# A change to a kernel

A Trainium2 kernel in raw Bass. Each change is traced through the code before it is run; then its result is given, and at the end why.

## The inputs

From the reference program:

~~~python
kernel_name = 'mk_flamingo_gated_d2_seqx_r8_8509d0'
~~~

The reference program's inputs, by name, type and shape:

~~~text
x: float32 [4, 512, 128]
ctx_1024: float32 [4, 77, 128]
itok_BxS_8_8191: int32 [4, 512]
itok_BxS2_1_8191: int32 [4, 77]
mask_BxSxS2_if1: int32 [4, 512, 77]
g_xattn: float32 [2]
g_ffn: float32 [2]
L0_xattn_Wq: float32 [128, 128]
L0_xattn_Wk: float32 [128, 128]
L0_xattn_Wv: float32 [128, 128]
L0_xattn_Wo: float32 [128, 128]
L0_xattn_bo: float32 [128]
L0_ffn_w_router: float32 [128, 8]
L0_ffn_w1: float32 [8, 128, 512]
L0_ffn_b1: float32 [8, 512]
L0_ffn_w2: float32 [8, 512, 128]
L0_ffn_b2: float32 [8, 128]
L1_xattn_W_q: float32 [128, 128]
L1_xattn_W_k: float32 [128, 128]
L1_xattn_W_v: float32 [128, 128]
L1_xattn_W_o: float32 [128, 128]
L1_ffn_gate_w: float32 [8, 128]
L1_ffn_w1: float32 [512, 8, 128]
L1_ffn_b1: float32 [8, 512]
L1_ffn_w2: float32 [128, 8, 512]
L1_ffn_b2: float32 [8, 128]
~~~

## The kernel

This version passes the check below. Parts that the changes do not touch are left out, as marked.

~~~python
from contextlib import ExitStack
import numpy as np
import concourse.bass as bass
from concourse import mybir
F32, F32R, BF16 = mybir.dt.float32, mybir.dt.float32r, mybir.dt.bfloat16
I32, U32 = mybir.dt.int32, mybir.dt.uint32
ALU, ACT, AX = mybir.AluOpType, mybir.ActivationFunctionType, mybir.AxisListType
B, Q, KV, D, H, HD = 4, 512, 77, 128, 16, 8
E, F, TOPK = 8, 512, 2
P = 128
LAYERS = 2
NT = B * Q // P
# ... lines 13 to 18 stand in the diff
CH = PW // NC3
FC = F // P
BW = FC + D
SLOTS = B * Q * TOPK // P + E - 1
PAIRS = NT * TOPK
RING = 8
HEAD, TAIL = 4, 3
ROUNDS = (SLOTS - HEAD - TAIL) // RING
BIG = 1e30
HUGE = 3e38
LN_EPS = 1e-5
C_ID, C_LO = 0, 128
C_HI = 256
C_TRI = C_HI + SLOTS
C_TK = C_TRI + P
C_P = C_TK + PAIRS
C_HM = C_P + 1
C_NEG = C_HM + JH
# ... lines 37 to 43 stand in the diff
def constant_table():
    c = np.zeros((P, C_END), np.float32)
    p = np.arange(P)
    c[:, C_ID:C_ID + P] = np.eye(P)
    c[:, C_LO:C_LO + P] = np.arange(P)
    c[:, C_HI:C_HI + SLOTS] = np.arange(SLOTS)
# ... lines 50 to 54 left out
    for j in range(JH):
        c[:96, C_HM + j] = (p[:96] % 32) // HD == j
    ratio = 2.0 ** (-8.0 / H)
    slope = np.array([ratio ** i for i in range(1, H + 1)], np.float32)
    high = (((slope.view(np.uint32) + 0x800) >> 12) << 12).astype(np.uint32).view(np.float32)
    for r, part in ((2, high), (3, slope - high), (4, high), (5, slope - high)):
        c[96 + r, C_NEG:C_NEG + H] = -part
    c[98:100, C_QA] = 1.0
    c[100:102, C_QA + 1] = 1.0
    c[96:98, C_QA + 2] = 1.0
    c[:H, C_SL] = slope
    for layer in range(LAYERS):
# ... lines 67 to 77 stand in the diff
    c[:, C_LE:C_LE + E * E] = (e[None, :] <= e[:, None]).reshape(1, -1)
    return c
def build(nc, x, ctxT, attnw, bo, gates, posq, posk, mask, router, w1, w2, b1, b2, consts, out):
    ctx = ExitStack()
    with ctx:
        def sb(name, shape, dt=F32):
            return ctx.enter_context(nc.sbuf_tensor(name, shape, dt))
        made = {}
        def sem(name):
            if name not in made:
                made[name] = ctx.enter_context(nc.semaphore(name))
            return made[name]
        cst = sb("cst", [P, C_END])
        aw = sb("aw", [P, LAYERS, 4, D])
        wq3 = sb("wq3", [P, LAYERS, G, 3, 32])
        rw = sb("rw", [P, LAYERS, E])
        X = sb("X", [P, NT, D])
        XM = sb("XM", [P, NT, D])
        xnT = sb("xnT", [P, 2, Q])
# ... lines 97 to 104 stand in the diff
        W1 = sb("W1", [P, E * F])
        W2 = sb("W2", [P, E * FC * D])
        BB = sb("BB", [P, E * BW])
        scratch = sb("scratch", [P, 4004])
        tgbo = sb("tgbo", [P, D])
        gt = sb("gt", [P, 4])
        tg = sb("tg", [P, 4])
# ... lines 112 to 127 stand in the diff
        hb = arenaB[:, 256:1280].rearrange("p (n f) -> p n f", n=2)
        ge = arenaB[:, 1280:3328].rearrange("p (n f) -> p n f", n=4)
        Yb = arenaB[:, 3328:3840].rearrange("p (n d) -> p n d", n=4)
        cmp1 = arenaA[:, 0:1024].rearrange("p (t e f) -> p t e f", t=NT, e=E)
        cmp2 = arenaA[:, 1024:2048].rearrange("p (t e f) -> p t e f", t=NT, e=E)
        ohlo = arenaA[:, 2048:4096].bitcast(BF16).rearrange("p (n c) -> p n c", n=PAIRS)
        ohhi = arenaA[:, 4096:4096 + PAIRS * SLOTS // 2].bitcast(BF16).rearrange("p (n c) -> p n c", n=PAIRS)
        ohpt = arenaA[:, 4736:4736 + PAIRS * SLOTS].bitcast(BF16).rearrange("p (n c) -> p n c", n=PAIRS)
        Yin = arenaA[:, 0:4096].rearrange("p (k t d) -> p k t d", k=TOPK, t=NT)
        posi = W1[96:128, 0:2048].bitcast(I32)
        posf = W1[96:128, 2048:4096]
        posh = W2[96:128, 0:2048].bitcast(F32R)
        KR = [W2[0:96, 1232 * l:1232 * l + 1232].bitcast(F32R) for l in range(LAYERS)]
        Vs = [W2[0:KV, 2464 + 512 * l:2464 + 512 * l + 512] for l in range(LAYERS)]
        mski = scratch[:, 0:NT * KV].bitcast(I32)
        ctxs = scratch[:, 1232:1232 + B * KV]
        kpi = scratch[0:H, 1540:1540 + B * KV].bitcast(I32)
        kpf = scratch[0:H, 1848:1848 + B * KV]
        kph = scratch[0:H, 2156:2156 + B * KV].bitcast(F32R)
        kpl = scratch[0:H, 2464:2464 + B * KV].bitcast(F32R)
        mcnt = scratch[:, 2772:2772 + NT * KV]
        wk3 = misc[:, 0:LAYERS * 3 * D].rearrange("p (l g a c) -> p l g a c", l=LAYERS, g=G, a=3)
        w3 = (wq3, wk3)
        qh32, ql32 = misc[:, 0:Q], misc[:, Q:2 * Q]
        L, rank, ex, tmpE = (qh32[:, 128 * i:128 * i + 128].rearrange("p (t e) -> p t e", e=E) for i in range(4))
        M = ql32[:, 0:256].rearrange("p (k t e) -> p k t e", k=TOPK, e=E)
        n16 = ql32[:, 256:384].rearrange("p (e t) -> p e t", e=E)
        slot = ql32[:, 384:416].rearrange("p (t k) -> p t k", k=TOPK)
        slotb = ql32[:, 416:480].rearrange("p (a n) -> p a n", a=2)
# ... lines 157 to 169 stand in the diff
        def bank(n):
            return PS[:, 512 * n:512 * n + 512]
        xnd = [nc.dram_tensor(f"xnd{l}", (B * Q, D), F32, kind="Internal").ap() for l in range(LAYERS)]
        yd = [nc.dram_tensor(f"yd{l}", (TOPK * B * Q, D), F32, kind="Internal").ap() for l in range(LAYERS)]
        def k_banks(l):
            return PS[:, 2048 * l:2048 * l + 2048].rearrange("p (g c) -> p g c", g=G)[:, :, 0:B * KV]
        def k_heads(engine, j):
            src, dst = KR[0].bitcast(F32).rearrange("p (n k) -> p n k", k=KV), kaug[0:96, 0, :, j, :]
            only = cst[0:96, C_HM + j:C_HM + j + 1]
            if engine is nc.scalar:
                return nc.scalar.activation(dst, src, ACT.Copy, scale=only)
# ... lines 181 to 186 stand in the diff
            return (SLOTS - j + 3) // 4
        ident = cst[:, C_ID:C_ID + P]
        x_v = x.rearrange("(t p) d -> p t d", p=P)
# ... lines 190 to 192 left out
        def _(sp):
            sp.dma_start(scratch[:, 1232:1232 + B * KV], ctxT).then_inc(sem("ctx_in"), 16)
            sp.dma_start(aw[:, 0], attnw[:, 0]).then_inc(sem("aw_in0"), 16)
            for b in range(B):
                sp.dma_start(X[:, TPB * b:TPB * b + TPB, :], x_v[:, TPB * b:TPB * b + TPB, :])\
                  .then_inc(sem(f"x_in{b}"), 16)
            sp.dma_start(aw[:, 1], attnw[:, 1]).then_inc(sem("aw_in1"), 16)
            sp.dma_start(mski, mask.rearrange("(t p) k -> p t k", p=P)).then_inc(sem("mask_in"), 16)
            sp.dma_start(rw[:, :, :], router).then_inc(sem("rw_in"), 16)
            def spread_v(l):
                sp.wait_ge(sem("v_ready"), l + 1)
                sp.wait_ge(sem("vbd_zero"), 1)
                for j in range(JH):
                    k = 0
                    while k < KV:
                        n, r = divmod(KV * j + k, CH)
                        m = min(CH - r, KV - k)
                        src = Vs[l][k:k + m, :].rearrange("k (b g j d) -> k (b g) j d", b=B, g=G, j=JH)
                        sp.dma_start(vbd[r:r + m, l, n, :, HD * j:HD * j + HD], src[:, :, j, :])\
                          .then_inc(sem(f"vbd_in{l}"), 16)
                        k += m
            def positions(b):
# ... lines 215 to 220 left out
                sp.dma_start(qaug[96:128, b % 2, :, :].bitcast(F32),
                             pos[96:128, Q * b:Q * b + Q].bitcast(F32).unsqueeze(1).to_broadcast([32, G, Q]))\
# ... lines 223 to 226 left out
            sp.wait_ge(sem("kconst_ready"), G)
            for h in range(H):
                g, j = divmod(h, JH)
                for r, src in enumerate((kph, kpl)):
                    dst = kaug[96 + r:97 + r, 1, B * g:B * g + B, j, :].bitcast(F32)
                    sp.dma_start(dst, src[h:h + 1, :].bitcast(F32).rearrange("p (b k) -> p b k", b=B))\
                      .then_inc(sem("kbias_in"), 16)
            def expert_weights(l):
# ... lines 235 to 238 left out
                sp.dma_start(biases[:, :, FC:BW], b2[l:l + 1].to_broadcast([P, E, D])).then_inc(sem(f"ew_in{l}"), 16)
            for l in range(LAYERS):
                if l == 0:
                    sp.wait_ge(sem("pos_ready"), 1)
                    sp.wait_ge(sem("kaug_ready"), 1)
                    sp.wait_ge(sem("kaug_ready1"), JH)
# ... lines 245 to 250 left out
                for b in range(B):
                    sp.wait_ge(sem(f"xm_ready{l}"), b + 1)
                    sp.dma_start(xnd[l].rearrange("(t p) d -> p t d", p=P)[:, TPB * b:TPB * b + TPB, :],
                                 XM[:, TPB * b:TPB * b + TPB, :]).then_inc(sem(f"xnd_in{l}"), 16)
# ... lines 255 to 266 left out
            for b in range(B):
                sp.wait_ge(sem("x_done1"), b + 1)
                sp.dma_start(out_v[:, TPB * b:TPB * b + TPB, :], X[:, TPB * b:TPB * b + TPB, :])\
# ... lines 270 to 272 left out
        def _(pool):
            chain = [0]
            def link(ins):
                chain[0] += 1
                ins.then_inc(sem("pool_chain"), 1)
# ... lines 278 to 288 stand in the diff
                pool.tensor_tensor(X[:, TPB * b:TPB * b + TPB, :], X[:, TPB * b:TPB * b + TPB, :],
                                   tgbo[:, :].unsqueeze(1).to_broadcast([P, TPB, D]), ALU.add)\
                    .then_inc(sem("xb_ready0"), 1)
# ... lines 292 to 294 left out
            link(pool.tensor_scalar(tgbo[:, :], tgbo[:, :], tg[:, 0:1], None, ALU.mult))
            biased(0)
            biased(1)
            neg = cst[96:128, C_NEG:C_NEG + H].rearrange("p (g j) -> p g j", g=G)
            kc = kaug[96:128, 1, :, :, :].rearrange("p (g b) j k -> p g b j k", g=G)
            for g in range(G):
                pool.tensor_copy(kc[:, g], neg[:, g, :].unsqueeze(1).unsqueeze(3).to_broadcast([32, B, JH, KV]))\
# ... lines 302 to 305 left out
            link(pool.tensor_scalar(kpf, kpf, cst[0:H, C_SL:C_SL + 1], None, ALU.mult))
# ... lines 307 to 310 left out
            for j in range(JH):
                pool.tensor_scalar(kaug[0:96, 1, :, j, :],
                                          KR[1].bitcast(F32).rearrange("p (n k) -> p n k", k=KV),
                                   cst[0:96, C_HM + j:C_HM + j + 1], None, ALU.mult)\
# ... lines 315 to 321 left out
            link(pool.tensor_scalar(posf, posf, cst[96:128, C_QA + 1:C_QA + 2],
                                    cst[96:128, C_QA + 2:C_QA + 3], ALU.mult, ALU.add))
            link(pool.tensor_scalar(posh, posh.bitcast(F32), cst[96:128, C_QA:C_QA + 1], None, ALU.mult))
            pool.tensor_tensor(pos[96:128, :], posh.bitcast(F32), posf, ALU.add).then_inc(sem("pos_ready"), 1)
# ... lines 326 to 328 left out
            pool.tensor_scalar(maskb[:, :, :], mcnt.rearrange("p (t k) -> p t k", t=NT), -BIG, None, ALU.mult)\
# ... lines 330 to 332 left out
            for l in range(LAYERS):
                if l:
                    pool.wait_ge(sem("y_ready0"), SLOTS)
# ... lines 336 to 339 left out
                    for b in range(B):
                        pool.wait_ge(sem("xn_ready1"), b + 1)
                        pool.wait_ge(sem("mask_ready"), 1)
                        pool.tensor_tensor(X[:, TPB * b:TPB * b + TPB, :], X[:, TPB * b:TPB * b + TPB, :],
                                           nanrow[:, TPB * b:TPB * b + TPB].unsqueeze(2).to_broadcast([P, TPB, D]),
                                           ALU.add).then_inc(sem("xb_ready1"), 1)
                        apart("xb_ready1", b + 1)
                def gather(s):
                    pool.indirect_dma_start(GX[:, s % RING, :], None, xnd[l],
                                            bass.IndirectOffsetOnAxis(ap=gidx[:, s:s + 1], axis=0))\
# ... lines 350 to 356 stand in the diff
                    if s + RING < SLOTS:
                        pool.wait_ge(sem(f"xT_ps{l}"), s + 1)
                        gather(s + RING)
# ... lines 360 to 364 left out
        def _(act):
            act.dma_start(cst[:, :], consts).then_inc(sem("cst_in"), 16)
            act.dma_start(gt[:, :], gates.to_broadcast([P, 4])).then_inc(sem("gt_in"), 16)
            act.dma_start(tgbo[:, :], bo.to_broadcast([P, D])).then_inc(sem("bo_in"), 16)
            act.dma_start(kpi, posk.to_broadcast([H, B * KV])).then_inc(sem("kpos_in"), 16)
            act.dma_start(posi, posq.to_broadcast([32, B * Q])).then_inc(sem("qpos_in"), 16)
            def triple(l, w):
                act.activation(w3[w][:, l], aw[:, l, w, :].rearrange("p (g c) -> p g c", g=G).unsqueeze(2)
                               .to_broadcast([P, G, 3, 32]), ACT.Copy).then_inc(sem("w3_ready"), 1)
# ... lines 374 to 377 left out
            act.activation(tg[:, :], gt[:, :], ACT.Tanh).then_inc(sem("tg_ready"), 1)
            def k_high(l):
                act.wait_ge(sem("k_ps"), l + 1)
                act.activation(KR[l].rearrange("p (g c) -> p g c", g=G), k_banks(l)[0:96], ACT.Copy,
                               scale=HD ** -0.5).then_inc(sem("kh_ready"), 1)
            def v_copy(l):
                act.wait_ge(sem("v_ps"), l + 1)
                act.activation(Vs[l], bank(4 + l)[0:KV, :], ACT.Copy).then_inc(sem("v_ready"), 1)
            def xnT_copy(l, b):
                act.wait_ge(sem(f"xt_ps{l}"), b + 1)
                act.activation(xnT[:, b % 2, :], bank(7), ACT.Copy).then_inc(sem(f"xt_ready{l}"), 1)
            def q_high(l, b, g):
                act.wait_ge(sem(f"q_ps{l}"), q_count(b, g))
                if g is None:
                    if l:
                        act.wait_ge(sem("s_ps0"), 2 * NT)
                    act.activation(qaug[0:96, 0, :, :], PS[0:96, 0:G * 512].rearrange("p (g c) -> p g c", g=G),
                                   ACT.Copy).then_inc(sem(f"qhi_ready{l}"), 1)
                    return
# ... lines 397 to 402 stand in the diff
                    act.wait_ge(sem("aw_in1"), 16)
                    triple(1, 1)
                    triple(1, 0)
# ... lines 406 to 408 left out
                    for j in (2, 3):
                        k_heads(act, j).then_inc(sem("kaug_a"), 1)
                xnT_copy(l, 0)
# ... lines 412 to 417 stand in the diff
                        n = 2 * t + hf
                        act.wait_ge(sem(f"sub{l}"), n + 1)
                        if t >= 2:
# ... lines 421 to 441 stand in the diff
                    if b >= 2:
                        act.wait_ge(sem(f"lg_ps{l}"), b - 1)
                    act.activation(xnT[:, b % 2, :], bank(b), ACT.Copy).then_inc(sem(f"xmt_ready{l}"), 1)
                act.wait_ge(sem(f"lsub{l}"), 1)
                act.activation(ex, tmpE, ACT.Exp).then_inc(sem(f"lexp{l}"), 1)
            def experts(l):
# ... lines 448 to 453 left out
                def w1_copy(s, c):
# ... lines 455 to 457 left out
                    act.activation(W1s[:, c % 4, :], W1[:, bass.ds(e, F)], ACT.Copy)\
# ... lines 459 to 471 left out
                for s in range(SLOTS - TAIL, SLOTS):
                    gelu(s, s)
            for l in range(LAYERS):
# ... lines 475 to 478 left out
        def _(pe):
# ... lines 480 to 492 left out
            reader = {}
            def take_bank7(l):
                if l in reader:
                    pe.wait_ge(sem(reader[l][0]), reader[l][1])
            def xn_turn(l, b):
                pe.wait_ge(sem(f"xn_ready{l}"), b + 1)
                take_bank7(l)
                for i in range(TPB):
                    last = pe.transpose(bank(7)[:, P * i:P * i + P], XM[:, TPB * b + i, :], ident)
                last.then_inc(sem(f"xt_ps{l}"), 1)
                reader[l] = (f"xt_ready{l}", b + 1)
            def q_product(l, b, g):
                pe.wait_ge(sem(f"xt_ready{l}"), b + 1)
                if b:
                    take_bank7(l)
                    reader[l] = (f"qlo_ready{l}", q_count(b, g))
                for h in (range(G) if b == 0 else (g,)):
                    last = pe.matmul(bank(h if b == 0 else 7)[0:96, :], three(l, 0, h), xnT[:, b % 2, :],
                                     start=True, stop=True)
                last.then_inc(sem(f"q_ps{l}"), 1)
            def scores(l, t):
                b = t // TPB
                if t == 0:
# ... lines 516 to 518 left out
                    else:
                        pe.wait_ge(sem("kaug_ready1"), JH)
                        pe.wait_ge(sem("kbias_in"), 16 * 2 * H)
                        pe.wait_ge(sem("maskb_ready"), 1)
                        pe.wait_ge(sem("identb_ready"), 1)
                if t % TPB == 0:
                    pe.wait_ge(sem(f"qlo_ready{l}"), q_count(b, G - 1))
# ... lines 526 to 528 left out
                for hf in range(2):
# ... lines 530 to 532 left out
                    for g in (2 * hf, 2 * hf + 1):
                        at = P * (t % TPB)
                        rhs = kaug[0:K, l, B * g + b, :, :].rearrange("p j k -> p (j k)")
                        last = pe.matmul(bank(g)[:, 0:GK], qaug[0:K, b % 2, g, at:at + P], rhs,
                                         start=True, stop=(l == 0))
                        if l:
                            last = pe.matmul(bank(g)[:, 0:GK].rearrange("p (j k) -> p j k", j=JH), identb[:, :],
                                             maskb[:, t, :].unsqueeze(1).to_broadcast([P, JH, KV]),
                                             start=False, stop=True)
                    last.then_inc(sem(f"s_ps{l}"), 1)
            def turn(l, t):
                for g in range(G):
                    m = G * t + g
                    if g % 2 == 0:
                        pe.wait_ge(sem(f"exp{l}"), 2 * t + g // 2 + 1)
                    if t == 0 and g == 0:
                        pe.wait_ge(sem(f"pad_ready{l}"), 1)
                    if m >= 2:
                        pe.wait_ge(sem(f"pt_ready{l}"), m - 1)
                    for c in range(NC3):
# ... lines 553 to 581 stand in the diff
                    k_product(0)
                    pe.wait_ge(sem("aw_in0"), 16)
                    v_product(0)
                    pe.wait_ge(sem("aw_in1"), 16)
                    v_product(1)
                xn_turn(l, 0)
# ... lines 588 to 590 left out
                q_product(l, 0, None)
                if l == 0:
                    pe.wait_ge(sem("v_ready"), 2)
# ... lines 594 to 619 stand in the diff
                    for i in range(TPB):
                        last = pe.transpose(bank(b)[:, P * i:P * i + P], XM[:, TPB * b + i, :], ident)
# ... lines 622 to 628 stand in the diff
                        t = TPB * b + i
                        last = pe.matmul(bank(7)[:, E * t:E * t + E], xnT[:, b % 2, P * i:P * i + P],
                                         rw[:, l, :], start=True, stop=True)
# ... lines 632 to 636 left out
                place = bank(6)[:, 0:(NT + 1) * E]
                pe.matmul(place[:, 0:NT * E], trib[:, :], Ab[:, :, :].rearrange("p t e -> p (t e)"),
                          start=True, stop=False, skip_group_check=True)
                for t in range(NT):
                    n = NT - t
                    last = pe.matmul(place[:, E * (t + 1):].rearrange("p (t e) -> p t e", e=E), onesb[:, :],
                                     Ab[:, t, :].unsqueeze(1).to_broadcast([P, n, E]),
# ... lines 644 to 646 left out
                for n in range(PAIRS):
                    last = pe.matmul(bank(5)[:, 0:2 * SLOTS], ohlo[:, n, :], ohpt[:, n, :],
                                     start=(n == 0), stop=(n == PAIRS - 1))
                last.then_inc(sem(f"inv_ps{l}"), 1)
            def experts(l):
                pe.wait_ge(sem(f"xof_ready{l}"), 1)
                pe.wait_ge(sem(f"ew_in{l}"), 16 * 4)
                at = {}
                def load_expert(s, c):
                    at[c] = pe.value_load(xofi[0:1, 0, bass.ds(s, 1)], min_val=0, max_val=(E - 1) * F)
                def x_turn(s, c, i):
# ... lines 658 to 660 left out
                    pe.transpose(bank(c % 2)[:, 0:P], GX[:, c % RING, :], ident).then_inc(sem(f"xT_ps{l}"), 1)
# ... lines 662 to 670 left out
                def down(s, c):
# ... lines 672 to 674 left out
                    for n in range(FC):
                        last = pe.matmul(bank(6 + c % 2)[:, 0:D], ge[:, c % 4, P * n:P * n + P],
                                         W2[:, bass.ds(at[c] + n * D, D)], start=(n == 0), stop=(n == FC - 1))
# ... lines 678 to 692 left out
                for s in range(SLOTS - TAIL, SLOTS):
                    load_expert(s, s)
                    if s + 2 < SLOTS:
                        up(s + 2, s + 2)
                    down(s, s)
            for l in range(LAYERS):
# ... lines 699 to 704 left out
        def _(dve):
            chain = [0]
            def link(ins):
# ... lines 708 to 741 stand in the diff
                dve.scalar_tensor_tensor(out=low, in0=k_banks(l)[32:64], scalar=HD ** -0.5,
                                         in1=low.bitcast(F32), op0=ALU.mult, op1=ALU.subtract)\
                   .then_inc(sem("kl_ready"), 1)
            def q_low(l, b, g):
                dve.wait_ge(sem(f"qhi_ready{l}"), q_count(b, g))
                if g is None:
                    low, ps = qaug[64:96, 0, :, :], PS[64:96, 0:G * 512].rearrange("p (g c) -> p g c", g=G)
                else:
                    low, ps = qaug[64:96, b % 2, g, :], bank(7)[64:96, :]
                dve.tensor_tensor(low, ps, low.bitcast(F32), ALU.subtract).then_inc(sem(f"qlo_ready{l}"), 1)
            def soft(l, t):
                ready = []
                for hf in range(2):
                    dve.wait_ge(sem(f"s_ps{l}"), 2 * t + hf + 1)
                    s = PS[:, 1024 * hf:1024 * hf + 1024].rearrange("p (g c) -> p g c", g=2)[:, :, 0:GK]\
                        .rearrange("p g (j k) -> p g j k", j=JH)
                    m = mx[:, hf, :].rearrange("p (g j) -> p g j", g=2)
                    dve.tensor_reduce(m, s, AX.X, ALU.max).then_inc(sem("dve_chain"), 1)
                    chain[0] += 1
                    ready.append((s, m, chain[0]))
                for hf, (s, m, count) in enumerate(ready):
                    dve.wait_ge(sem("dve_chain"), count)
                    if t >= 1:
                        dve.wait_ge(sem(f"exp{l}"), 2 * t + hf - 1)
# ... lines 766 to 791 stand in the diff
                    for j in (0, 1):
                        last = k_heads(nc.vector, j)
                    last.then_inc(sem("kaug_ready"), 1)
# ... lines 795 to 821 stand in the diff
                full = [P, NT, E, E]
                other = L.unsqueeze(2).to_broadcast(full)
                own = L.unsqueeze(3).to_broadcast(full)
                dve.tensor_tensor(cmp1, other, own, ALU.is_equal)
                link(dve.tensor_reduce(small[:, 0, :], L, AX.X, ALU.max))
                dve.tensor_tensor(cmp1, cmp1, cst[:, C_LT:C_LT + E * E].rearrange("p (e f) -> p e f", e=E)
                                  .unsqueeze(1).to_broadcast(full), ALU.mult)
                dve.tensor_tensor(tmpE, L, small[:, 0, :].unsqueeze(2).to_broadcast([P, NT, E]),
                                  ALU.subtract).then_inc(sem(f"lsub{l}"), 1)
                link(dve.tensor_tensor(cmp2, other, own, ALU.is_gt))
                link(dve.tensor_tensor(cmp1, cmp1, cmp2, ALU.add))
                link(dve.tensor_reduce(rank, cmp1, AX.X, ALU.add))
# ... lines 834 to 838 left out
                link(dve.tensor_reduce(small[:, 1, :], ex, AX.X, ALU.add))
                link(dve.reciprocal(small[:, 2, :], small[:, 1, :]))
                link(dve.tensor_scalar(small[:, 2, :], small[:, 2, :], tg[:, 2 + l:3 + l], None, ALU.mult))
                for k in range(TOPK):
                    link(dve.tensor_tensor(tmpE, ex, M[:, k, :, :], ALU.mult))
                    link(dve.tensor_reduce(small[:, 3, :], tmpE, AX.X, ALU.add))
                    link(dve.tensor_tensor(wk[:, k, :], small[:, 3, :], small[:, 2, :], ALU.mult))
                dve.wait_ge(sem(f"place_ps{l}"), 1)
                place = bank(6)[:, 0:NT * E].rearrange("p (t e) -> p t e", e=E)
                count = bank(6)[:, NT * E:(NT + 1) * E]
                link(dve.tensor_copy(tbl[:, 0, :], count))
                link(dve.tensor_tensor(n16, tbl[:, 0, :].unsqueeze(2).to_broadcast([P, E, NT]),
                                       cst[:, C_J:C_J + NT].unsqueeze(1).to_broadcast([P, E, NT]), ALU.is_gt))
                link(dve.tensor_reduce(tbl[:, 1, :], n16, AX.X, ALU.add))
                sq = n16[:, :, 0:E]
                for row, c0 in ((2, C_LT), (3, C_LE)):
                    link(dve.tensor_tensor(sq, tbl[:, 1, :].unsqueeze(1).to_broadcast([P, E, E]),
                                           cst[:, c0:c0 + E * E].rearrange("p (e f) -> p e f", e=E), ALU.mult))
                    link(dve.tensor_reduce(tbl[:, row, :], sq, AX.X, ALU.add))
                link(dve.tensor_scalar(tbl[:, 2, :], tbl[:, 2, :], float(P), None, ALU.mult))
# ... lines 859 to 889 left out
                dve.tensor_tensor(sidx[:, :], idf[:, 0, :], idf[:, 2, :], ALU.add).then_inc(sem(f"sidx_ready{l}"), 1)
            def experts(l):
                dve.wait_ge(sem(f"xof_ready{l}"), 1)
                dve.wait_ge(sem(f"ew_in{l}"), 16 * 4)
                at = {}
                def load_expert(s, c):
                    at[c] = dve.value_load(xofi[0:1, 1, bass.ds(s, 1)], min_val=0, max_val=(E - 1) * BW)
                def x_copy(s, c):
# ... lines 898 to 900 left out
                    dve.tensor_copy(XT[:, c % 2, :], bank(c % 2)[:, 0:P]).then_inc(sem(f"xT_ready{l}"), 1)
# ... lines 902 to 933 left out
                for s in range(SLOTS - TAIL, SLOTS):
                    load_expert(s, s)
                    if s + 2 < SLOTS:
# ... lines 937 to 939 left out
            def combine(l, b):
                dve.wait_ge(sem(f"y_in{l}{b}"), 16 * TOPK)
                for k in range(TOPK):
                    for t in range(TPB * b, TPB * b + TPB):
                        last = dve.scalar_tensor_tensor(out=X[:, t, :], in0=Yin[:, k, t, :], scalar=wk[:, k, t:t + 1],
                                                        in1=X[:, t, :], op0=ALU.mult, op1=ALU.add)
                    if k < TOPK - 1:
                        link(last)
                last.then_inc(sem(f"x_done{l}"), 1)
            attention(0)
            routing(0)
# ... lines 951 to 960 stand in the diff
            for b in range(B):
                combine(1, b)
_OUT = ((B * Q, D), "float32")
def kernel(**inputs):
# ... lines 965 to 971 left out
    w1 = np.stack([T(a["L0_ffn_w1"], (1, 0, 2)).reshape(D, E * F), T(a["L1_ffn_w1"], (2, 1, 0)).reshape(D, E * F)])
    w2 = np.stack([T(a["L0_ffn_w2"].reshape(E, FC, P, D), (2, 0, 1, 3)).reshape(P, E * FC * D),
                   T(a["L1_ffn_w2"].reshape(D, E, FC, P), (3, 1, 2, 0)).reshape(P, E * FC * D)])
    arrays = {
        "x": a["x"].reshape(B * Q, D),
        "ctxT": T(a["ctx_1024"].reshape(B * KV, D)),
        "attnw": attnw,
        "bo": a["L0_xattn_bo"].reshape(1, D),
        "gates": np.concatenate([a["g_xattn"].reshape(1, 2), a["g_ffn"].reshape(1, 2)], 1),
        "posq": a["itok_BxS_8_8191"].reshape(1, B * Q),
        "posk": a["itok_BxS2_1_8191"].reshape(1, B * KV),
        "mask": a["mask_BxSxS2_if1"].reshape(B * Q, KV),
# ... lines 984 to 986 left out
        "b1": np.stack([T(a[f"L{l}_ffn_b1"].reshape(E, FC, P), (2, 0, 1)) for l in range(LAYERS)]),
        "b2": np.stack([a[f"L{l}_ffn_b2"] for l in range(LAYERS)]),
# ... lines 989 to 1000 left out
~~~

## The check

Each version is built for the chip and then run in the instruction-level simulator with its race detector on. The run must end, and the outputs must be finite and agree with the reference within bounds. A version can fail by a data race, a semaphore race, a deadlock, NaN or inf, wrong values, a read of memory that it has not written, or a refusal by the build. The simulator fills memory that was never written with NaN and refuses most reads of bytes that still belong to an earlier tile. The race detector takes semaphore waits and drains, with what follows from them, as order. Queue order serves between TensorE's matmuls and transposes, except in the row-tile case below; on another engine it does not order a compute instruction's write after an earlier compute instruction's read, whatever the distance. It also counts as data races, when nothing orders them, two engines on one PSUM bank and 32-partition quadrant, reads included; two matmuls from different row tiles of one tiling mode into one bank and quadrant; and two Pool instructions in which different Q7 cores both read or both write the same 16 partitions, the cores being counted from each operand's start partition. A wait on an engine's compute instruction covers its earlier compute instructions. Most reads of SBUF or PSUM bytes last written under another tensor's name are refused, padding included.

## Change 1, to the kernel above

~~~diff
--- before.py
+++ after.py
@@ -13,6 +13,7 @@
 TPB = Q // P
 G = 4
 JH = H // G
+VW = JH * HD + JH
 GK = JH * KV
 PW = GK + 1
 NC3 = 3
@@ -37,7 +38,7 @@
 C_QA = C_NEG + H
 C_SL = C_QA + 3
 C_BD = C_SL + 1
-C_J = C_BD + LAYERS * NC3 * 32
+C_J = C_BD + LAYERS * NC3 * JH
 C_LT = C_J + NT
 C_LE = C_LT + E * E
 C_END = C_LE + E * E
@@ -67,11 +68,11 @@
         for n in range(NC3):
             for i in range(CH):
                 r = n * CH + i
-                at = C_BD + (layer * NC3 + n) * 32
+                at = C_BD + (layer * NC3 + n) * JH
                 if r < GK:
-                    c[i, at + HD * (r // KV):at + HD * (r // KV) + HD] = 1.0
+                    c[i, at + r // KV] = 1.0
                 elif layer == 1:
-                    c[i, at:at + 32] = 1.0
+                    c[i, at:at + JH] = 1.0
     c[:, C_J:C_J + NT] = P * np.arange(NT)
     e = np.arange(E)
     c[:, C_LT:C_LT + E * E] = (e[None, :] < e[:, None]).reshape(1, -1)
@@ -97,8 +98,8 @@
         misc = sb("misc", [P, 2 * Q])
         qaug = sb("qaug", [P, 2, G, Q], F32R)
         kaug = sb("kaug", [P, LAYERS, G * B, JH, KV], F32R)
-        vbd = sb("vbd", [CH, LAYERS, NC3, B * G, 32])
-        rden = sb("rden", [P, 256])
+        vbd = sb("vbd", [CH, LAYERS, NC3, B * G, VW])
+        rsmall = sb("rsmall", [P, 256])
         pos = sb("pos", [P, B * Q], F32R)
         maskb = sb("maskb", [P, NT, KV], BF16)
         nanrow = sb("nanrow", [P, NT])
@@ -112,16 +113,18 @@
         identb = sb("identb", [P, P], BF16)
         trib = sb("trib", [P, P], BF16)
         onesb = sb("onesb", [P, P], BF16)
-        stat = sb("stat", [P, TPB, 6])
-        mv = sb("mv", [P, TPB, 2])
-        rstd = sb("rstd", [P, 3, TPB])
+        stat = misc[:, 768:864].rearrange("p (t a) -> p t a", a=6)
+        mv = misc[:, 864:896].rearrange("p (t a) -> p t a", a=2)
+        rstd = misc[:, 896:944].rearrange("p (a t) -> p a t", a=3)
         mx = sb("mx", [P, 2, 8])
+        rd = sb("rd", [P, H])
         arenaA = sb("arenaA", [P, 6144])
         arenaB = sb("arenaB", [P, 4216])
-        PT = arenaA[0:CH, :].rearrange("p (u m q) -> p u m q", u=2, m=G * NC3)
+        PT = arenaA[0:CH, 0:2 * G * NC3 * P].rearrange("p (u m q) -> p u m q", u=2, m=G * NC3)
         Dm = arenaB[:, 0:2 * 2 * GK].rearrange("p (n g k) -> p n g k", n=2, g=2)
         Pr = arenaB[:, 4 * GK:4 * GK + 2 * G * PW].rearrange("p (u g k) -> p u g k", u=2, g=G)
-        OT = arenaB[:, 3704:4216].rearrange("p (u q) -> p u q", u=2)
+        OQ = arenaB[:, 3704:3960].rearrange("p (u c) -> p u c", u=2)
+        OT = arenaB[:, 3960:4216].rearrange("p (u q) -> p u q", u=2)
         GX = arenaA[:, 0:RING * D].rearrange("p (n d) -> p n d", n=RING)
         W1s = arenaA[:, RING * D:RING * D + 4 * F].rearrange("p (n f) -> p n f", n=4)
         XT = arenaB[:, 0:256].rearrange("p (n d) -> p n d", n=2)
@@ -157,13 +160,13 @@
         xof = arenaB[0:1, 0:SLOTS * E].rearrange("p (s e) -> p s e", e=E)
         Ab = sb("Ab", [P, NT, E], BF16)
         wk = sb("wk", [P, TOPK, NT])
-        small = rden[:, 168:168 + 4 * NT].rearrange("p (a t) -> p a t", a=4)
-        tbl = sb("tbl", [P, 4, E])
-        sloti = sb("sloti", [P, 3, PAIRS], I32)
-        xoff = sb("xoff", [1, SLOTS + 1])
+        small = rsmall[:, 160:160 + 4 * NT].rearrange("p (a t) -> p a t", a=4)
+        tbl = rsmall[:, 224:256].rearrange("p (a e) -> p a e", a=4)
+        xoff = arenaB[0:1, 400:400 + SLOTS]
+        sloti = arenaB[:, 512:512 + 3 * PAIRS].bitcast(I32).rearrange("p (a n) -> p a n", a=3)
         xofi = sb("xofi", [1, 2, SLOTS + 1], I32)
-        idf = rden[:, 0:3 * SLOTS].rearrange("p (a s) -> p a s", a=3)
-        idi = rden[:, 128:128 + SLOTS].bitcast(I32)
+        idf = rsmall[:, 0:3 * SLOTS].rearrange("p (a s) -> p a s", a=3)
+        idi = rsmall[:, 3 * SLOTS:4 * SLOTS].bitcast(I32)
         gidx = sb("gidx", [P, SLOTS], U32)
         sidx = sb("sidx", [P, SLOTS], U32)
         PS = ctx.enter_context(nc.psum_tensor("PS", [P, 8 * 512], F32))
@@ -181,6 +184,7 @@
             return nc.vector.tensor_scalar(dst, src, only, None, ALU.mult)
         def q_count(b, g):
             return 1 if b == 0 else G * b + g - 2
+        Q_GROUP = (0, 2, 3)
         def gathers_of(j):
             return (SLOTS - j + RING - 1) // RING
         def scatters_of(j):
@@ -278,11 +282,15 @@
                 pool.wait_ge(sem("pool_chain"), chain[0])
             def apart(name, count):
                 pool.wait_ge(sem(name), count)
-            pool.memset(vbd[:, :, :, :, :], 0.0).then_inc(sem("vbd_zero"), 1)
+            pool.memset(vbd[:, :, :, :, 0:JH * HD], 0.0).then_inc(sem("vbd_zero"), 1)
             pool.memset(onesb[:, :], 1.0).then_inc(sem("ones_ready"), 1)
             pool.memset(Pr[:, :, :, GK:PW], 1.0).then_inc(sem("pad_ready0"), 1)
             pool.wait_ge(sem("cst_in"), 16)
             pool.tensor_copy(identb[:, :], ident).then_inc(sem("identb_ready"), 1)
+            ones_of = cst[0:CH, C_BD:C_BD + LAYERS * NC3 * JH].rearrange("p (n j) -> p n j", j=JH)
+            pool.tensor_copy(vbd[:, :, :, :, JH * HD:VW].rearrange("p l c n j -> p (l c) n j"),
+                             ones_of.unsqueeze(2).to_broadcast([CH, LAYERS * NC3, B * G, JH]))\
+                .then_inc(sem("vden_ready"), 1)
             pool.tensor_copy(trib[:, :], cst[:, C_TRI:C_TRI + P]).then_inc(sem("trib_ready"), 1)
             def biased(b):
                 pool.wait_ge(sem("xn_ready0"), b + 1)
@@ -350,7 +358,7 @@
                         .then_inc(sem(f"gath{s % RING}"), 16)
                 pool.wait_ge(sem(f"gidx_ready{l}"), 1)
                 pool.wait_ge(sem(f"xnd_in{l}"), 16 * B)
-                pool.wait_ge(sem(f"resid{l}"), B * 2)
+                pool.wait_ge(sem(f"resid{l}"), NT)
                 for s in range(RING):
                     gather(s)
                 for s in range(SLOTS):
@@ -397,6 +405,11 @@
                 if b >= 2:
                     act.wait_ge(sem(f"s_ps{l}"), 2 * TPB * (b - 1))
                 act.activation(qaug[0:96, b % 2, g, :], bank(7)[0:96, :], ACT.Copy).then_inc(sem(f"qhi_ready{l}"), 1)
+            def o_copy(l, t):
+                act.wait_ge(sem(f"ot_ps{l}"), t + 1)
+                if t >= 2:
+                    act.wait_ge(sem(f"y_ps{l}"), t - 1)
+                act.activation(OT[:, t % 2, :], bank(5)[:, NC3 * P:512], ACT.Copy).then_inc(sem(f"ot_ready{l}"), 1)
             def attention(l):
                 if l == 0:
                     k_high(0)
@@ -412,6 +425,7 @@
                 q_high(l, 0, None)
                 if l == 0:
                     k_high(1)
+                xnT_copy(l, 1)
                 for t in range(NT):
                     b = t // TPB
                     for hf in range(2):
@@ -421,21 +435,23 @@
                             act.wait_ge(sem(f"pt_ps{l}"), G * (t - 1))
                         act.activation(Pr[:, t % 2, 2 * hf:2 * hf + 2, 0:GK], Dm[:, hf, :, :], ACT.Exp)\
                            .then_inc(sem(f"exp{l}"), 1)
-                    if t % TPB in (1, 2) and b + 1 < B:
-                        q_high(l, b + 1, 2 * (t % TPB - 1))
-                    v = t // 2
-                    if t % 2 == 0 and v >= 2:
-                        act.wait_ge(sem(f"o_ps{l}"), v - 1)
+                    if b + 1 < B and t % TPB < 3:
+                        q_high(l, b + 1, Q_GROUP[t % TPB])
+                    if t >= 2:
+                        o_copy(l, t - 2)
+                        act.wait_ge(sem(f"o_ps{l}"), t - 1)
                     for g in range(G):
                         m = G * t + g
                         act.wait_ge(sem(f"pt_ps{l}"), m + 1)
-                        dst = PT[:, v % 2, NC3 * g:NC3 * g + NC3, P * (t % 2):P * (t % 2) + P]
-                        act.activation(dst, bank(4 + m % 2)[0:CH, 0:NC3 * P].rearrange("p (c q) -> p c q", c=NC3),
+                        act.activation(PT[:, t % 2, NC3 * g:NC3 * g + NC3, :],
+                                       bank(4 + m % 2)[0:CH, 0:NC3 * P].rearrange("p (c q) -> p c q", c=NC3),
                                        ACT.Copy).then_inc(sem(f"pt_ready{l}"), 1)
-                    if t % TPB == 0 and b + 1 < B:
-                        xnT_copy(l, b + 1)
-                    if t % TPB in (1, 2) and b + 1 < B:
-                        q_high(l, b + 1, 2 * (t % TPB - 1) + 1)
+                    if b + 1 < B and t % TPB == 0:
+                        q_high(l, b + 1, 1)
+                    if b + 2 < B and t % TPB == 3:
+                        xnT_copy(l, b + 2)
+                for t in (NT - 2, NT - 1):
+                    o_copy(l, t)
             def routing(l):
                 for b in range(B):
                     act.wait_ge(sem(f"xmt_ps{l}"), b + 1)
@@ -553,29 +569,31 @@
                         last = pe.transpose(bank(4 + m % 2)[0:CH, P * c:P * c + P],
                                             Pr[:, t % 2, g, CH * c:CH * c + CH], ident)
                     last.then_inc(sem(f"pt_ps{l}"), 1)
-            def values(l, v):
-                b = v // 2
-                pe.wait_ge(sem(f"pt_ready{l}"), 2 * G * (v + 1))
-                if v == 0:
+            def values(l, t):
+                b = t // TPB
+                pe.wait_ge(sem(f"pt_ready{l}"), G * (t + 1))
+                if t == 0:
                     pe.wait_ge(sem(f"vbd_in{l}"), 16 * 6)
-                else:
-                    pe.wait_ge(sem(f"ot_ready{l}"), v)
-                for den in range(2):
+                    pe.wait_ge(sem("vden_ready"), 1)
+                if t >= 2:
+                    pe.wait_ge(sem(f"oq_ready{l}"), t - 1)
+                for g in range(G):
+                    at = 256 * (t % 2) + VW * g
                     for c in range(NC3):
-                        for g in range(G):
-                            at = C_BD + (l * NC3 + c) * 32
-                            lhs = cst[0:CH, at:at + 32] if den else vbd[:, l, c, G * b + g, :]
-                            last = pe.matmul(bank(6)[32 * g:32 * g + 32, 256 * den:256 * den + 256], lhs,
-                                             PT[:, v % 2, NC3 * g + c, :], start=(c == 0), stop=(c == NC3 - 1))
+                        last = pe.matmul(bank(6)[:, at:at + VW], PT[:, t % 2, NC3 * g + c, :],
+                                         vbd[:, l, c, G * b + g, :], start=(c == 0), stop=(c == NC3 - 1))
                 last.then_inc(sem(f"o_ps{l}"), 1)
-            def out_product(l, v):
-                pe.wait_ge(sem(f"ot_ready{l}"), v + 1)
-                take_bank7(l)
-                reader[l] = (f"resid{l}", v + 1)
-                for i in range(2):
-                    last = pe.matmul(bank(7)[:, P * i:P * i + P], OT[:, v % 2, P * i:P * i + P],
-                                     aw[:, l, 3, :], start=True, stop=True)
-                last.then_inc(sem(f"y_ps{l}"), 1)
+            def o_turn(l, t):
+                pe.wait_ge(sem(f"oq_ready{l}"), t + 1)
+                if t:
+                    pe.wait_ge(sem(f"ot_ready{l}"), t)
+                pe.transpose(bank(5)[:, NC3 * P:512], OQ[:, t % 2, :], ident).then_inc(sem(f"ot_ps{l}"), 1)
+            def out_product(l, t):
+                pe.wait_ge(sem(f"ot_ready{l}"), t + 1)
+                if t:
+                    pe.wait_ge(sem(f"resid{l}"), t)
+                pe.matmul(bank(4)[:, NC3 * P:512], OT[:, t % 2, :], aw[:, l, 3, :], start=True, stop=True)\
+                  .then_inc(sem(f"y_ps{l}"), 1)
             def attention(l):
                 if l == 0:
                     pe.wait_ge(sem("w3_ready"), 1)
@@ -594,26 +612,33 @@
                     pe.wait_ge(sem("w3_ready"), 3)
                     k_product(1)
                     reader[0] = ("kl_ready", 2)
+                xn_turn(l, 1)
                 pe.wait_ge(sem(f"qlo_ready{l}"), 1)
                 scores(l, 0)
                 for t in range(NT):
                     b = t // TPB
                     if t + 1 < NT:
                         scores(l, t + 1)
-                    if t % TPB in (1, 2) and b + 1 < B:
-                        q_product(l, b + 1, 2 * (t % TPB - 1))
+                    if b + 1 < B and t % TPB < 3:
+                        q_product(l, b + 1, Q_GROUP[t % TPB])
+                    if t >= 1:
+                        values(l, t - 1)
+                    if t >= 3:
+                        out_product(l, t - 3)
+                    if t >= 2:
+                        o_turn(l, t - 2)
                     if l == 0 and t == 0:
                         pe.wait_ge(sem("kl_ready"), 2)
                     turn(l, t)
-                    if t % TPB == 0 and b + 1 < B:
-                        xn_turn(l, b + 1)
-                    if t % TPB in (1, 2) and b + 1 < B:
-                        q_product(l, b + 1, 2 * (t % TPB - 1) + 1)
-                    if t % 2:
-                        if t > 1:
-                            out_product(l, t // 2 - 1)
-                        values(l, t // 2)
-                out_product(l, NT // 2 - 1)
+                    if b + 1 < B and t % TPB == 0:
+                        q_product(l, b + 1, 1)
+                    if b + 2 < B and t % TPB == 3:
+                        xn_turn(l, b + 2)
+                values(l, NT - 1)
+                out_product(l, NT - 3)
+                for t in (NT - 2, NT - 1):
+                    o_turn(l, t)
+                    out_product(l, t)
             def routing(l):
                 for b in range(B):
                     pe.wait_ge(sem(f"xm_ready{l}"), b + 1)
@@ -622,7 +647,7 @@
                     last.then_inc(sem(f"xmt_ps{l}"), 1)
                 if l == 0:
                     pe.wait_ge(sem("rw_in"), 16)
-                pe.wait_ge(sem(f"resid{l}"), 2 * B)
+                pe.wait_ge(sem(f"resid{l}"), NT)
                 for b in range(B):
                     pe.wait_ge(sem(f"xmt_ready{l}"), b + 1)
                     for i in range(TPB):
@@ -708,34 +733,33 @@
                 chain[0] += 1
                 ins.then_inc(sem("dve_chain"), 1)
                 dve.wait_ge(sem("dve_chain"), chain[0])
-            def normalise(src, dst):
-                for i in range(TPB):
+            def normalise(src, dst, n):
+                for i in range(n):
                     last = dve.bn_stats(stat[:, i, :], src[:, i, :])
                 link(last)
-                for i in range(TPB):
+                for i in range(n):
                     last = dve.bn_aggr(mv[:, i, :], stat[:, i, :])
                 link(last)
-                y, yi, var, t = rstd[:, 0, :], rstd[:, 0, :].bitcast(I32), rstd[:, 1, :], rstd[:, 2, :]
-                link(dve.tensor_scalar(var, mv[:, :, 1], LN_EPS, None, ALU.add))
+                y, yi, var, t = rstd[:, 0, 0:n], rstd[:, 0, 0:n].bitcast(I32), rstd[:, 1, 0:n], rstd[:, 2, 0:n]
+                link(dve.tensor_scalar(var, mv[:, 0:n, 1], LN_EPS, None, ALU.add))
                 link(dve.tensor_scalar(yi, var.bitcast(I32), 1, None, ALU.logical_shift_right))
+                dve.tensor_scalar(var, var, -0.5, None, ALU.mult)
                 link(dve.tensor_scalar(yi, yi, -1.0, float(0x5F3759DF), ALU.mult, ALU.add))
                 for _ in range(3):
                     link(dve.tensor_tensor(t, y, y, ALU.mult))
                     link(dve.tensor_tensor(t, t, var, ALU.mult))
-                    link(dve.tensor_scalar(t, t, -0.5, 1.5, ALU.mult, ALU.add))
-                    link(dve.tensor_tensor(y, y, t, ALU.mult))
-                for i in range(TPB):
+                    link(dve.scalar_tensor_tensor(out=y, in0=t, scalar=1.5, in1=y, op0=ALU.add, op1=ALU.mult))
+                for i in range(n):
                     last = dve.tensor_scalar(dst[:, i, :], src[:, i, :], mv[:, i, 0:1], y[:, i:i + 1],
                                              ALU.subtract, ALU.mult)
                 return last
-            def batch_tiles(t, b):
-                return t[:, TPB * b:TPB * b + TPB, :]
-            def norm_x(l, b):
-                if l == 0:
-                    dve.wait_ge(sem(f"x_in{b}"), 16)
+            def norm_x(l, b, n):
+                if l == 0:
+                    for a in range(b, b + n):
+                        dve.wait_ge(sem(f"x_in{a}"), 16)
                 else:
                     dve.wait_ge(sem("xnd_in0"), 16 * B)
-                normalise(batch_tiles(X, b), batch_tiles(XM, b)).then_inc(sem(f"xn_ready{l}"), 1)
+                normalise(X[:, TPB * b:], XM[:, TPB * b:], TPB * n).then_inc(sem(f"xn_ready{l}"), n)
             def k_low(l):
                 dve.wait_ge(sem("kh_ready"), l + 1)
                 low = KR[l][32:64].rearrange("p (g c) -> p g c", g=G)
@@ -766,26 +790,29 @@
                     dve.tensor_tensor(Dm[:, hf, :, :].rearrange("p g (j k) -> p g j k", j=JH), s,
                                       m.unsqueeze(3).to_broadcast([P, 2, JH, KV]), ALU.subtract)\
                        .then_inc(sem(f"sub{l}"), 1)
-            def divide(l, v):
-                dve.wait_ge(sem(f"o_ps{l}"), v + 1)
-                link(dve.reciprocal(rden[:, :], bank(6)[:, 256:512]))
-                dve.tensor_tensor(OT[:, v % 2, :], bank(6)[:, 0:256], rden[:, :], ALU.mult)\
-                   .then_inc(sem(f"ot_ready{l}"), 1)
-            def residual(l, v):
-                dve.wait_ge(sem(f"y_ps{l}"), v + 1)
-                dve.wait_ge(sem(f"xb_ready{l}"), v // 2 + 1)
-                xs = X[:, 2 * v:2 * v + 2, :]
-                ins = dve.scalar_tensor_tensor(out=xs, in0=bank(7)[:, 0:256].rearrange("p (t d) -> p t d", t=2),
-                                               scalar=tg[:, l:l + 1], in1=xs, op0=ALU.mult, op1=ALU.add)
-                ins.then_inc(sem(f"resid{l}"), 1)
-                if v % 2:
-                    b = v // 2
-                    dve.wait_ge(sem(f"resid{l}"), v + 1)
+            def divide(l, t):
+                dve.wait_ge(sem(f"o_ps{l}"), t + 1)
+                ps = bank(6)[:, 256 * (t % 2):256 * (t % 2) + G * VW].rearrange("p (g c) -> p g c", g=G)
+                link(dve.reciprocal(rd[:, :].rearrange("p (g j) -> p g j", g=G), ps[:, :, JH * HD:VW]))
+                if t >= 2:
+                    dve.wait_ge(sem(f"ot_ps{l}"), t - 1)
+                dve.tensor_tensor(OQ[:, t % 2, :].rearrange("p (g j d) -> p g j d", g=G, j=JH),
+                                  ps[:, :, 0:JH * HD].rearrange("p g (j d) -> p g j d", j=JH),
+                                  rd[:, :].rearrange("p (g j) -> p g j", g=G).unsqueeze(3)
+                                  .to_broadcast([P, G, JH, HD]), ALU.mult).then_inc(sem(f"oq_ready{l}"), 1)
+            def residual(l, t):
+                dve.wait_ge(sem(f"y_ps{l}"), t + 1)
+                b = t // TPB
+                dve.wait_ge(sem(f"xb_ready{l}"), b + 1)
+                dve.scalar_tensor_tensor(out=X[:, t, :], in0=bank(4)[:, NC3 * P:512], scalar=tg[:, l:l + 1],
+                                         in1=X[:, t, :], op0=ALU.mult, op1=ALU.add).then_inc(sem(f"resid{l}"), 1)
+                if t % TPB == TPB - 1:
+                    dve.wait_ge(sem(f"resid{l}"), t + 1)
                     dve.wait_ge(sem(f"xt_ps{l}"), b + 1)
-                    normalise(batch_tiles(X, b), batch_tiles(XM, b)).then_inc(sem(f"xm_ready{l}"), 1)
+                    normalise(X[:, TPB * b:], XM[:, TPB * b:], TPB).then_inc(sem(f"xm_ready{l}"), 1)
             def attention(l):
                 if l == 0:
-                    norm_x(0, 0)
+                    norm_x(0, 0, 1)
                     dve.wait_ge(sem("cst_in"), 16)
                     k_low(0)
                     dve.wait_ge(sem("kl_ready"), 1)
@@ -795,27 +822,28 @@
                 q_low(l, 0, None)
                 if l == 0:
                     k_low(1)
-                    norm_x(0, 1)
+                    norm_x(0, 1, B - 1)
                 for t in range(NT):
                     b = t // TPB
                     soft(l, t)
-                    if l == 0 and t == 12:
+                    if l == 0 and t == 14:
                         dve.wait_ge(sem("maskb_ready"), 1)
                         link(dve.tensor_reduce(nanrow[:, :], mcnt.rearrange("p (t k) -> p t k", t=NT), AX.X, ALU.min))
                         link(dve.tensor_scalar(nanrow[:, :], nanrow[:, :], -HUGE, 10.0, ALU.mult, ALU.mult))
                         dve.tensor_scalar(nanrow[:, :], nanrow[:, :], 0.0, None, ALU.mult).then_inc(sem("mask_ready"), 1)
-                    if t % 2 == 0 and t >= 4:
-                        residual(l, t // 2 - 2)
-                    if t % TPB in (1, 2) and b + 1 < B:
-                        for g in (0, 1):
-                            q_low(l, b + 1, 2 * (t % TPB - 1) + g)
-                    if t % TPB == 2 and b + 2 < B:
-                        norm_x(l, b + 2)
-                    if t % 2 == 0 and t >= 2:
-                        divide(l, t // 2 - 1)
-                residual(l, NT // 2 - 2)
-                divide(l, NT // 2 - 1)
-                residual(l, NT // 2 - 1)
+                    if t >= 2:
+                        divide(l, t - 2)
+                    if b + 1 < B and t % TPB < 3:
+                        q_low(l, b + 1, Q_GROUP[t % TPB])
+                    if t >= 4:
+                        residual(l, t - 4)
+                    if b + 1 < B and t % TPB == 0:
+                        q_low(l, b + 1, 1)
+                divide(l, NT - 2)
+                residual(l, NT - 4)
+                divide(l, NT - 1)
+                for t in range(NT - 3, NT):
+                    residual(l, t)
             def routing(l):
                 dve.wait_ge(sem(f"lg_ps{l}"), B)
                 link(dve.tensor_copy(L, bank(7)[:, 0:NT * E].rearrange("p (t e) -> p t e", e=E)))
@@ -951,10 +979,11 @@
             experts(0)
             for b in range(B):
                 combine(0, b)
-                if b < 2:
-                    dve.wait_ge(sem("x_done0"), b + 1)
-                    norm_x(1, b)
+                if b == 0:
+                    dve.wait_ge(sem("x_done0"), 1)
+                    norm_x(1, 0, 1)
             dve.wait_ge(sem("x_done0"), B)
+            norm_x(1, 1, B - 1)
             attention(1)
             routing(1)
             experts(1)
~~~

### Trace

1. The hunks in order:
- `VW` = 4*8+4 = 36. `C_BD` tables shrink from 32 to 4 columns, so `C_J` moves.
- `vbd` widens to 36; `rden` becomes `rsmall`.
- `stat`, `mv` and `rstd` move into `misc` 768:944; `rd` is new; `PT` holds 128 queries; `OQ` and `OT` split arenaB 3704:4216.
- `small`, `tbl`, `idf` and `idi` lie in `rsmall`; `xoff` and `sloti` lie in `arenaB`.
- `Q_GROUP` is new.
- Pool: partial memset of `vbd`, plus a copy of the denominator columns with `vden_ready`. `resid` target goes to NT.
- ACT: `o_copy` reads bank 5 columns 384:512; loop order changes.
- PE: `values` per tile into bank 6 halves, `o_turn` into bank 5 384:512, `out_product` into bank 4 384:512.
- DVE: `normalise` takes n, `divide` and `residual` go per tile, x norms are batched.

2. Constants. CH = 309/3 = 103. Row r < 308 gets a 1 at `at + r // KV`, which is 0 to 3. Row 308 gets ones only in layer 1, as before. The table still fits its index arithmetic: `C_J` = 480+24 = 504 and `C_END` = 648.

3. `vbd`. `pool.memset(vbd[..., 0:JH * HD])` writes columns 0:32 and the copy writes 32:36 over partitions 0:103. The l stride 1728 is three c strides of 576, so `(l c)` folds. `spread_v` writes 8j to 8j+8, under 32, after `vbd_zero`. `values` waits for both `vbd_in` and `vden_ready` at t=0. Nothing unwritten is read.

4. Space. Printed tensors in words: cst 648, aw 1024, wq3 768, rw 16, X and XM 4096, xnT 1024, misc 1024, qaug 4096, kaug 9856, vbd 3456, rsmall 256, pos 2048, maskb 616, nanrow 16, W1 and W2 8192, BB 1056, scratch 4004, tgbo/gt/tg 136, three bf16 squares 192, mx and rd 32, arenas 10360, Ab 64, wk 32, xofi 80, gidx and sidx 78. The sum is 53170 words, or 212680 bytes. About 208 KiB is about 212,800 bytes, leaving roughly 100 bytes. The old sum was 80 bytes smaller. Rounding of small tensors adds some tens of bytes. The total fits.

5. Aliases. `wk3` ends at misc 768, where `stat` starts. `n16` (768:896) and `slot` (896:928) overlap the statistics; can a routing write meet a normalise read? Routing starts after `lg_ps`, which follows `xm_ready`, whose instruction was the last reader. `idf` 0:117, `idi` 117:156, `small` 160:224 and `tbl` 224:256 are disjoint. `xoff` at 400:439 is past `xof` at 312, `sloti` is at 512:608. Their consumers are in lines left out.

6. `normalise(…, n)`. With n = 12, stat uses 72 of 96 columns. `var` is scaled by -0.5 after the linked shift read it, and the next link covers that write. The step y = (t + 1.5)*y matches the old Newton step. `xn_ready` rises by 1, then 3, and waiters ask for b+1.

7. Progress. At iteration t, PE issues scores(t+1), a q product, values(t-1), out_product(t-3), o_turn(t-2), turn(t). `o_turn` needs divide(t-2), which DVE runs after soft(t). out_product(t-3) needs o_copy(t-3) from ACT iteration t-1, and `resid` >= t-3, that is residual(t-4), which sits after divide(t-2) and a q_low whose product PE has already issued. ACT's copies for t wait on turn(t). No cycle appears. The bank 7 order of q groups is 0, 1, 2, 3, and `q_count` agrees.

8. Accumulation in bank 6. Each g runs its c = 0, 1, 2 before the next g starts, so a start clears only finished groups' bits. Values survive. Columns reach 256+144 = 400.

9. Bank 6 between PE and DVE. `values` waits `if t >= 2: pe.wait_ge(sem(f"oq_ready{l}"), t - 1)`. For t=1 there is no such wait. divide(0) reads `bank(6)[:, 0:144]` on DVE; values(1) writes `bank(6)[:, 256:400]` on all four quadrants. Is there another order? PE iteration 2 before values(1): scores(3), at most ordered after soft(2); q_product(1, 3), which waits on `xt_ready` and on a `qlo_ready` from iteration 1; then `pt_ready` >= 8. ACT's tile 1 copies wait on `pt_ps` 8 and nothing from divide(0). DVE iteration 2 runs soft(2), then divide(0), which waits `o_ps` >= 1. So divide(0) starts after values(0), and values(1) may start in the same stretch. No wait in either direction joins them.

10. Middle trip, t=5. values(5) waits `oq_ready` >= 4, meaning divide(0..3). The earlier o_turn(3) also asks for 4. divide(4) needs `o_ps` >= 5, which is values(4), and comes after soft(6). values(5) in PE iteration 6 comes after scores(7), which soft(6) can release. divide(4) and values(5) are unordered and meet on bank 6. The different halves do not help: the Trainium skill's PSUM page puts the hazard at bank and quadrant, disjoint columns included. The removed line waited on `ot_ready` for every v >= 1 and closed this.

11. Bank 5. turn(t) for m = 4t+1 waits `exp` 2t+1 and `pt_ready` >= 4t, both met by ACT work issued before o_copy(t-2). That copy reads bank 5 columns 384:512 while the transpose writes 0:384. This pair is also unordered.

12. Bank 4. residual(t-3) on DVE reads 384:512 in iteration t+1. PE's turn(t) writes columns 0:384, and ACT reads them. The guard, `resid` >= t before out_product(t), covers the next product but not those transposes. This is a third conflict of the same kind.

13. Forecast. The build should hold with a small margin, and the arithmetic should be right. The first fault met should be the shared banks: turn against o_copy on bank 5, or values(1) against divide(0) on bank 6, both in iteration 2 of layer 0. The pairs have no ordering path on any schedule, so the race detector should report them as PSUM bank conflicts.

Verdict before the run: it fails with a data race (chance of passing: 4 in 100).

### Result

The version failed with a data race.

~~~text
PsumBankConflict: PSUM bank conflict (core 0): PE WRITE(PS) and the earlier DVE READ(PS) both use PSUM bank 6, partitions 0-31, and nothing orders them: the earlier instruction is DVE instruction #96 and engine PE is only synchronized with DVE instructions through #94.
Prior Instruction I-5780 : DVE TensorTensor wait:S[dve_chain]>=35 out=[dt.float32@arenaB_set+3704:[[4216, 128], [1, 128]]] in=[dt.float32@PS_set+3072:[[4096, 128], [36, 4], [1, 32]], dt.float32@rd_set:[[16, 128], [1, 16], [0, 8]]] op=AluOpType.mult  update:S[oq_ready0]++1
Current Instruction I-2384 :  PE Matmult wait:S[pt_ready0]>=8 out=[dt.float32@PS_set+3328:[[4096, 128], [1, 36]]] in=[dt.float32@vbd_set:[[3456, 103], [1, 36]], dt.float32@arenaA_set+1536:[[6144, 103], [1, 128]]] start_tensor_calc=True stop_tensor_calc=False tile_size=(128, 128) tile_position=(0, 0) 
~~~

## Trying a fix

Steps 9 and 10 found this: the PE Matmult at PS+3328 is values(1), waiting only for `pt_ready0` >= 8, and the DVE TensorTensor is divide(0), bumping `oq_ready0`. Bank 6 needs `oq_ready` >= t in `values`. Steps 11 and 12's banks 5 and 4 need mending too.

~~~diff
--- before.py
+++ after.py
@@ -566,4 +566,6 @@
                     if m >= 2:
                         pe.wait_ge(sem(f"pt_ready{l}"), m - 1)
+                    if t >= 2 and g == 1:
+                        pe.wait_ge(sem(f"ot_ready{l}"), t - 1)
                     for c in range(NC3):
                         last = pe.transpose(bank(4 + m % 2)[0:CH, P * c:P * c + P],
@@ -576,8 +578,8 @@
                     pe.wait_ge(sem(f"vbd_in{l}"), 16 * 6)
                     pe.wait_ge(sem("vden_ready"), 1)
-                if t >= 2:
-                    pe.wait_ge(sem(f"oq_ready{l}"), t - 1)
+                if t:
+                    pe.wait_ge(sem(f"oq_ready{l}"), t)
                 for g in range(G):
-                    at = 256 * (t % 2) + VW * g
+                    at = G * VW * (t % 2) + VW * g
                     for c in range(NC3):
                         last = pe.matmul(bank(6)[:, at:at + VW], PT[:, t % 2, NC3 * g + c, :],
@@ -593,5 +595,6 @@
                 if t:
                     pe.wait_ge(sem(f"resid{l}"), t)
-                pe.matmul(bank(4)[:, NC3 * P:512], OT[:, t % 2, :], aw[:, l, 3, :], start=True, stop=True)\
+                pe.wait_ge(sem(f"oq_ready{l}"), min(t + 2, NT))
+                pe.matmul(bank(6)[:, NC3 * P:512], OT[:, t % 2, :], aw[:, l, 3, :], start=True, stop=True)\
                   .then_inc(sem(f"y_ps{l}"), 1)
             def attention(l):
@@ -622,8 +625,8 @@
                     if b + 1 < B and t % TPB < 3:
                         q_product(l, b + 1, Q_GROUP[t % TPB])
+                    if t >= 3:
+                        out_product(l, t - 3)
                     if t >= 1:
                         values(l, t - 1)
-                    if t >= 3:
-                        out_product(l, t - 3)
                     if t >= 2:
                         o_turn(l, t - 2)
@@ -635,6 +638,6 @@
                     if b + 2 < B and t % TPB == 3:
                         xn_turn(l, b + 2)
+                out_product(l, NT - 3)
                 values(l, NT - 1)
-                out_product(l, NT - 3)
                 for t in (NT - 2, NT - 1):
                     o_turn(l, t)
@@ -793,5 +796,5 @@
             def divide(l, t):
                 dve.wait_ge(sem(f"o_ps{l}"), t + 1)
-                ps = bank(6)[:, 256 * (t % 2):256 * (t % 2) + G * VW].rearrange("p (g c) -> p g c", g=G)
+                ps = bank(6)[:, G * VW * (t % 2):G * VW * (t % 2 + 1)].rearrange("p (g c) -> p g c", g=G)
                 link(dve.reciprocal(rd[:, :].rearrange("p (g j) -> p g j", g=G), ps[:, :, JH * HD:VW]))
                 if t >= 2:
@@ -805,5 +808,5 @@
                 b = t // TPB
                 dve.wait_ge(sem(f"xb_ready{l}"), b + 1)
-                dve.scalar_tensor_tensor(out=X[:, t, :], in0=bank(4)[:, NC3 * P:512], scalar=tg[:, l:l + 1],
+                dve.scalar_tensor_tensor(out=X[:, t, :], in0=bank(6)[:, NC3 * P:512], scalar=tg[:, l:l + 1],
                                          in1=X[:, t, :], op0=ALU.mult, op1=ALU.add).then_inc(sem(f"resid{l}"), 1)
                 if t % TPB == TPB - 1:
~~~

The products move to bank 6, columns 384:512, above values' 0:288, leaving bank 4 to turn and ACT. Issued before values, each product is covered by the next divide's `o_ps` wait; `resid` and `oq_ready` order the DVE reads before new writes. The `ot_ready` wait orders o_copy before turn on bank 5. Every new wait targets work whose inputs PE has already issued, so no deadlock appears. Left-out routing lines over the moved views remain the main risk. Chance of passing: 80 in 100.

The patched version passed the check.

The run confirms that the patched version passes; it was not run on a chip. The patch cures the fault. It gives up the overlap of `values(t)` with `divide(t - 1)`. Bank 7, where the kernel had the product, is another place. No hunk was tested alone. The sentence above that "each product is covered by the next divide's `o_ps` wait" fails for the last two products: they follow `values(l, NT - 1)`. Both wait for `oq_ready` >= NT instead, so every divide has finished before they write bank 6.

## Why change 1 failed

The deciding rule is in the Trainium skill's PSUM page and in the check: the hazard is per bank and quadrant, disjoint columns included. In the passing kernel `pe.wait_ge(sem(f"ot_ready{l}"), v)` for every v >= 1 protected bank 6. By that page, a TensorE write overlapping a VectorE read raises `PSUM_COLLISION` and can return wrong data, so a chip run is at risk (not run).

The trace in hindsight. Step 9 decided it and found the exact pair, counts included; step 10 generalised it correctly.

The result settles bank 6. The bank 5 and bank 4 conflicts of steps 11 and 12 follow from the code but were not reported. The patched version removes both: `turn` waits `ot_ready` >= t - 1 at g == 1, before it writes bank 5, and the product moves to bank 6 columns 384:512, where PE and DVE are its only users during the tile loop.

Step 9's order through `scores` and step 5's consumers of `xoff` and `sloti` rest on left-out lines.

To carry over. When a change double-buffers by columns inside one PSUM bank and relaxes the writer's wait to the reader of two tiles back, check the writer against the immediately preceding reader: the hazard covers the whole bank and quadrant.
